# A change to a kernel

A Trainium2 kernel in raw Bass. Each change is traced through the code before it is run; then its result is given, and at the end why.

## The inputs

From the reference program:

~~~python
kernel_name = 'mk_perceiver_d2_seqx_r4_699a8a'
~~~

The reference program's inputs, by name, type and shape:

~~~text
x: float32 [16, 64, 256]
ctx_1024: float32 [16, 1024, 256]
fside_BxS2_0: float32 [16, 1024]
mask_BxS2_bf0: bool [16, 1024]
mask_BxS2_bk0: bool [16, 1024]
L0_xattn_Wq: float32 [256, 256]
L0_xattn_bq: float32 [256]
L0_xattn_Wkv: float32 [256, 512]
L0_xattn_bkv: float32 [512]
L0_xattn_Wout: float32 [256, 256]
L0_xattn_bout: float32 [256]
L0_attn_Wq: float32 [256, 256]
L0_attn_bq: float32 [256]
L0_attn_Wk: float32 [256, 256]
L0_attn_bk: float32 [256]
L0_attn_Wv: float32 [256, 256]
L0_attn_bv: float32 [256]
L0_ffn_w_router: float32 [256, 8]
L0_ffn_w1: float32 [8, 256, 1024]
L0_ffn_w2: float32 [8, 1024, 256]
L0_ffn_bias: float32 [1, 1, 256]
L1_xattn_Wq_w: float32 [256, 256]
L1_xattn_Wq_b: float32 [256]
L1_xattn_Wkv_w: float32 [512, 256]
L1_xattn_Wkv_b: float32 [512]
L1_xattn_out_w: float32 [256, 256]
L1_xattn_out_b: float32 [256]
L1_attn_w_qkv: float32 [256, 768]
L1_attn_w_proj: float32 [256, 256]
L1_attn_b_proj: float32 [256]
L1_ffn_w_gate: float32 [704, 256]
L1_ffn_w_up: float32 [704, 256]
L1_ffn_w_down: float32 [256, 704]
~~~

## The kernel

This version passes the check below. Parts that the changes do not touch are left out, as marked.

~~~python
from contextlib import ExitStack
import numpy as np
import concourse.bass as bass
from concourse import mybir
ALU = mybir.AluOpType
ACT = mybir.ActivationFunctionType
F32 = mybir.dt.float32
F32R = mybir.dt.float32r
U32 = mybir.dt.uint32
U8 = mybir.dt.uint8
AX = mybir.AxisListType.X
P = 128
B, S, D = 16, 64, 256
S2 = 1024
H, HD = 16, 16
T = B * S
NT = T // P
G = D // P
# ... lines 19 to 34 left out
    def __init__(self, eng, sem, base=0):
        self.eng, self.sem, self.base, self.n = eng, sem, base, 0
# ... lines 37 to 44 left out
def take_moments(dve, i, x, stats, moments, added, seen):
    def aggregate(t):
        dve.wait_ge(seen, 2 * t + 1)
        dve.bn_aggr(moments[:, t, :], stats[:, t, :]).then_inc(seen, 1)
    if i:
# ... lines 50 to 56 stand in the diff
        rstd, shifted, power = sb("rstd", [P, NT]), sb("shifted", [P, NT]), sb("power", [P, NT])
        ps = [ctx.enter_context(nc.psum_tensor(f"{tag}_turn{i}", [P, 512], F32)) for i in range(2)]
# ... lines 59 to 64 stand in the diff
            c.add(dve.memset(power[:, :], -0.5))
            c.add(dve.tensor_scalar(shifted[:, :], moments[:, :, 1], EPS, None, ALU.add))
            dve.wait_ge(rooted, 1)
            for i in range(NT):
                dve.tensor_scalar(xn[:, i, :], x[:, i, :], moments[:, i, 0:1], rstd[:, i:i + 1],
                                  ALU.subtract, ALU.mult).then_inc(normed, 1)
        @block.gpsimd
        def _(pool):
            pool.wait_ge(stat_step, 2)
            pool.tensor_tensor(rstd[:, :], shifted[:, :], power[:, :], ALU.pow).then_inc(rooted, 1)
        @block.tensor
        def _(pe):
            for i in range(NT):
                if i % 2 == 0 and i >= 4:
                    pe.wait_ge(copied, i // 2 - 1)
                pe.wait_ge(normed, i + 1)
                for g in range(G):
                    at = (g * 2 + i % 2) * P
                    last = pe.transpose(ps[i // 2 % 2][:, at:at + P], xn[:, i, g * P:(g + 1) * P], ident)
                if i % 2:
                    last.then_inc(turned, 1)
        @block.scalar
        def _(act):
            for j in range(NT // 2):
                act.wait_ge(turned, j + 1)
                out, turned_ = xnT[:, :, j * 2 * P:(j + 1) * 2 * P], ps[j % 2][:, :].rearrange("p (g t) -> p g t", g=G)
                if by_position:
                    batches = 2 * P // S
                    out = xnT[:, :, :].rearrange("p g (s b) -> p g b s", b=B)[:, :, j * batches:(j + 1) * batches, :]
                    turned_ = turned_.rearrange("p g (b s) -> p g b s", s=S)
                act.copy(out, turned_).then_inc(copied, 1)
class First:
    def __init__(self, nc, scope, tag, ctxT, w):
        sb = lambda n, s, d=F32: scope.enter_context(nc.sbuf_tensor(f"{tag}_{n}", s, d))
        sem = lambda n: scope.enter_context(nc.semaphore(f"{tag}_{n}"))
# ... lines 100 to 103 left out
        self.wo = self.wk
        (self.wk_hi, self.wv_hi), (self.wk_lo, self.wv_lo) = ([sb(f"w{k}_{part}", [P, G, D], F32R) for k in "kv"]
                                                              for part in ("hi", "lo"))
        self.bq, self.bk, self.bv, self.bo = (sb(f"b{k}", [P, G if k != "o" else D]) for k in "qkvo")
# ... lines 108 to 110 left out
        self.wo_loaded = sem("wo_loaded")
# ... lines 112 to 116 left out
    def load_queries(self, sp):
        sp.dma_start(self.wq[:, :, :], self.w["wq"]).then_inc(self.q_loaded, 16)
        sp.dma_start(self.bq[:, :], self.w["bq"]).then_inc(self.q_loaded, 16)
        for t, k in ((self.bk, "bk"), (self.bv, "bv"), (self.bo, "bo")):
            sp.dma_start(t[:, :], self.w[k]).then_inc(self.rows_loaded, 16)
    def load_out(self, sp):
        sp.wait_ge(self.w_lo_done, 2)
        sp.dma_start(self.wo[:, :, :], self.w["wo"]).then_inc(self.wo_loaded, 16)
# ... lines 125 to 135 left out
        pool.wait_ge(self.w_hi_done, n + 1)
        pool.tensor_tensor(out[:, :, :], whole[:, :, :], part[:, :, :].bitcast(F32), ALU.subtract).then_inc(self.w_lo_done, 1)
    def rest_of_context(self, pool, piece):
        at = slice(piece * 256, (piece + 1) * 256)
# ... lines 140 to 146 stand in the diff
        psum = lambda n, s: ctx.enter_context(nc.psum_tensor(f"{tag}_{n}", s, F32))
        raw, ctxT = first.raw, first.ctxT
        ctx_hi, ctx_lo = ([of, sb(f"ctx_{k}1", [P, G, S2], F32R)] for k, of in (("hi", first.ctx_hi), ("lo", first.ctx_lo)))
        bias_sb = [sb(f"bias{i}", [P, S2]) for i in range(2)]
# ... lines 151 to 162 left out
        stats, moments, rstd = sb("stats", [P, NT, 6]), sb("moments", [P, NT, 2]), sb("rstd", [P, NT])
        shifted, power = sb("shifted", [P, NT]), sb("power", [P, NT])
        xn_flat = probT[:, 0:2, :, :].rearrange("p a k q -> p (a k q)")
        xn = xn_flat.rearrange("p (i d) -> p i d", i=NT)
        xnT = probT[:, 2:4, :, :].rearrange("p a k q -> p (a k q)").rearrange("p (g t) -> p g t", g=G)
# ... lines 168 to 170 left out
        ps_s = [psum(f"scores{i}", [P, S2]) for i in range(2)]
        ps_t = [psum(f"turn{i}", [P, 4 * P]) for i in range(2)]
        ps_o, ps_p = psum("out", [P, 512]), psum("proj", [P, 512])
        ctx_loaded, q_loaded, rows_loaded = first.ctx_loaded, first.q_loaded, first.rows_loaded
        w_lo_done, hi_done, lo_done = first.w_lo_done, first.hi_done, first.lo_done
        first_q_stored, first_q_loaded = ([sem(f"first_q_{n}{g}") for g in range(G)] for n in ("stored", "loaded"))
        q_stored, stacked_q_loaded = sem("q_stored"), sem("stacked_q_loaded")
        added, seen = sem("added"), sem("seen")
# ... lines 179 to 181 left out
        q_projected, q_step = sem("q_projected"), sem("q_step")
        key_ready, value_ready, key_hi_done, key_lo_done, value_copied = (sem(n) for n in ("key_ready", "value_ready", "key_hi_done", "key_lo_done", "value_copied"))
        qbd_ready, scores_ready, max_ready = sem("qbd_ready"), sem("scores_ready"), sem("max_ready")
        exp_done, inverse_ready, prob_ready = sem("exp_done"), sem("inverse_ready"), sem("prob_ready")
# ... lines 186 to 191 stand in the diff
            masks_loaded, masks_step, rows_stored = sem("masks_loaded"), sem("masks_step"), sem("rows_stored")
            x_loaded, ident_loaded = [sem(f"x_loaded{h}") for h in range(2)], sem("ident_loaded")
        block = ctx.enter_context(nc.Block())
        q_jobs = [(g, c) for c in range(T // 512) for g in range(G)]
        q_banks = [ps_s[1][:, 0:512], ps_s[1][:, 512:1024], ps_p[:, :], ps_o[:, :]]
        first_banks = [ps_s[0][:, 0:512], ps_s[0][:, 512:1024], ps_p[:, :], ps_o[:, :]]
        def batches(eng, body):
            body(0, 0)
            with eng.Fori(0, B // 2 - 2) as k:
                body(2 * k + 1, 1)
                body(2 * k + 2, 0)
            body(B - 3, 1)
            body(B - 2, 0)
            body(B - 1, 1)
# ... lines 206 to 232 left out
        def in_last(b, count):
            return isinstance(b, int) and b >= B - count
        def split_steps(b):
            return (3, 4, 6, 7) if is_first(b) else SPLIT_STEPS
        def loads(b, par):
            return (b - par) * 8 + 16
        @block.sync
        def _(sp):
# ... lines 241 to 256 left out
            def store_queries(n, stored):
                (g, c), at = q_jobs[n], slice(q_jobs[n][1] * 512, q_jobs[n][1] * 512 + 512)
                sp.wait_ge(q_step, 3 * n + 3)
                sp.dma_start(q_rows[0, g * P:(g + 1) * P, at], q_hi(g, c)).then_inc(stored, 16)
                sp.dma_start(q_rows[1, g * P:(g + 1) * P, at], q_lo(g, c)).then_inc(stored, 16)
# ... lines 262 to 267 left out
            def first_keys(n):
                if n % 4 == 0:
                    sp.wait_ge(key_lo_done, n // 2 + 2)
                load_keys(n)
            if start is not None:
# ... lines 273 to 278 left out
                sp.dma_start(ident, start["ident"]).then_inc(ident_loaded, 16)
                sp.dma_start(half_mask[:, :], start["half_mask"]).then_inc(ident_loaded, 16)
# ... lines 281 to 313 left out
            def next_keys(b, g):
                sp.wait_ge(key_lo_done, 4 * b + 6 + 2 * g)
# ... lines 316 to 319 left out
            def body(b, par):
# ... lines 321 to 332 left out
                if not in_last(b, 2):
                    sp.wait_ge(max_ready, 8 * b + 8)
# ... lines 335 to 337 left out
            sp.wait_ge(first.wo_loaded, 16)
# ... lines 339 to 343 left out
        def _(pe):
            def project_key(b, par, piece):
# ... lines 346 to 349 left out
                else:
                    if piece == 0:
                        pe.wait_ge(lo_done, 4 * b + 4)
                    pe.wait_ge(key_lo_done, 4 * b + piece)
# ... lines 354 to 360 left out
            def project_value(b, par, piece):
                if is_first(b):
                    pe.wait_ge(w_lo_done, 2)
                    pe.wait_ge(key_lo_done, piece + 1)
                elif isinstance(b, int) and b == 1 and piece == 0:
                    pe.wait_ge(q_step, 3 * 3 + 1)
                else:
                    pe.wait_ge(value_copied, 4 * b + piece)
                    if piece == 2:
                        pe.wait_ge(out_copied, 2 * b - 1)
                    if piece == 0:
                        pe.wait_ge(out_copied, 2 * b - 2)
# ... lines 373 to 379 left out
            def scores(b, par, n):
# ... lines 381 to 387 left out
                else:
                    pe.wait_ge(max_ready, s - 1)
# ... lines 390 to 394 left out
            def turn(b, n):
                s = 8 * b + n
                pe.wait_ge(prob_ready, s + 1)
                for part in range(2):
                    if not (is_first(b) and n == 0):
                        pe.wait_ge((turn_copied_a, turn_copied_v)[part], s)
                    for k in range(4):
                        kt = part * 4 + k
                        last = pe.transpose(ps_t[part][:, k * P:(k + 1) * P], prob[n % 2][:, kt * P:(kt + 1) * P], ident)
                    last.then_inc(turn_ready, 1)
            def weigh(b, par, g):
                s = 8 * b + 4 * g + 3
                if g == 0:
                    pe.wait_ge(value_copied, 4 * b + (4 if in_last(b, 1) else 6))
                elif not in_last(b, 1):
                    pe.wait_ge(value_copied, 4 * b + 8)
                if not (is_first(b) and g == 0):
                    pe.wait_ge(out_copied, 2 * b + g)
# ... lines 413 to 420 left out
            def turn_tokens(half):
                for j in (2 * half, 2 * half + 1):
                    if half:
                        pe.wait_ge(copied, j - 1)
                    for i in (2 * j, 2 * j + 1):
                        pe.wait_ge(normed, i + 1)
                        for g in range(G):
                            at = (g * 2 + i % 2) * P
                            last = pe.transpose(ps_t[j % 2][:, at:at + P], xn[:, i, g * P:(g + 1) * P], ident)
                    last.then_inc(turned, 1)
            def project_queries(n):
# ... lines 432 to 435 left out
                for k in range(G):
                    last = pe.matmul(q_banks[n], wq[:, k, g * P:(g + 1) * P],
                                     xnT[:, k, c * 512:(c + 1) * 512], start=(k == 0), stop=(k == G - 1))
# ... lines 439 to 441 left out
            if start is not None:
                pe.wait_ge(ident_loaded, 32)
                pe.wait_ge(q_loaded, 32)
            turn_tokens(0)
            for n in range(G):
                project_queries(n)
# ... lines 448 to 453 stand in the diff
                    if is_first(b) and n < G:
# ... lines 455 to 468 stand in the diff
                g, c = piece // 2, piece % 2
                at = slice(c * 512, (c + 1) * 512)
                dve.wait_ge(key_hi_done, 4 * b + piece + 1)
                dve.scalar_tensor_tensor(out=key_lo[:, g, at], in0=key_bank(b, piece)[:, :], scalar=bk[:, g:g + 1],
                                         in1=key_hi[:, g, at].bitcast(F32), op0=ALU.add, op1=ALU.subtract
                                         ).then_inc(key_lo_done, 1)
            def maxima(b, par, n):
                s = 8 * b + n
                if n == 0:
                    dve.wait_ge(bias_loaded[par], loads(b, par))
# ... lines 479 to 482 left out
                dve.tensor_tensor_reduce(negated[n % 2], ps_s[n % 2][:, :], bias_sb[par][:, :], -1.0,
                                         3.0e38, ALU.add, ALU.min, negmax[:, n % 2:n % 2 + 1]).then_inc(max_ready, 1)
# ... lines 485 to 490 left out
            def copy_turn(b, n):
                s = 8 * b + n
                g, j = n // 4, n % 4
                dve.wait_ge(turn_ready, 2 * s + 2)
                if j == 0 and not (is_first(b) and g == 0):
                    dve.wait_ge(pv_done, 2 * b + g)
                dve.tensor_copy(probT[:, j, 4:8, :], ps_t[1][:, :].rearrange("p (k q) -> p k q", k=4)
                                ).then_inc(turn_copied_v, 1)
            def copy_out(b, g):
# ... lines 500 to 503 left out
                dve.scalar_tensor_tensor(out=oT[:, g, bass.ds(b * S, S)], in0=ps_o[:, S:2 * S],
                                         scalar=half_mask[:, 1:2], in1=half[:, :],
                                         op0=ALU.mult, op1=ALU.add).then_inc(out_copied, 1)
            def note(i):
                if start is not None:
                    dve.wait_ge(x_loaded[i // 4], 16)
                if taken is not None:
                    dve.wait_ge(added, 2 * i + 2)
                dve.bn_stats(stats[:, i, :], x[:, i, :]).then_inc(seen, 1)
            def add_taken(i, k):
                if k == 0:
                    dve.wait_ge(taken["loaded"][i // 2], 32)
                else:
                    dve.wait_ge(added, 2 * i + 1)
                dve.scalar_tensor_tensor(out=x[:, i, :], in0=first.home[k][:, i, :], scalar=taken["weight"][:, i, k:k + 1],
                                         in1=x[:, i, :], op0=ALU.mult, op1=ALU.add).then_inc(added, 1)
            def aggregate(i):
                dve.wait_ge(seen, 2 * i + 1)
                dve.bn_aggr(moments[:, i, :], stats[:, i, :]).then_inc(seen, 1)
# ... lines 523 to 534 left out
            def shift(half):
                at = slice(4 * half, 4 * half + 4)
                dve.wait_ge(seen, 8 * half + 8)
                dve.tensor_scalar(shifted[:, at], moments[:, at, 1], EPS, None, ALU.add).then_inc(stat_step, 1)
# ... lines 539 to 594 left out
            def body(b, par):
                for n in range(8):
# ... lines 597 to 604 left out
                    if is_first(b) and n < G:
                        dve.wait_ge(first_q_stored[n], 32)
                    maxima(b, par, n)
                    if is_first(b) and n < G:
# ... lines 609 to 619 stand in the diff
                at = slice(piece * 256, (piece + 1) * 256)
                if piece == 0:
                    act.wait_ge(ctx_loaded, 16 * b + 16)
                    if not (isinstance(b, int) and b < 2):
# ... lines 624 to 639 left out
            def exponentials(b, n):
                s = 8 * b + n
                act.wait_ge(max_ready, s + 1)
# ... lines 643 to 647 left out
            def copy_turn(b, n):
                s = 8 * b + n
                g, j = n // 4, n % 4
                act.wait_ge(turn_ready, 2 * s + 1)
                if j == 0 and not (is_first(b) and g == 0):
                    act.wait_ge(half_weighed, 2 * b + g)
                act.copy(probT[:, j, 0:4, :], ps_t[0][:, :].rearrange("p (k q) -> p k q", k=4)
                         ).then_inc(turn_copied_a, 1)
# ... lines 656 to 683 left out
        def _(pool):
# ... lines 685 to 715 left out
            if start is not None:
# ... lines 717 to 719 left out
            if start is not None:
                pool.wait_ge(ident_loaded, 32)
            pool.wait_ge(normed, NT)
            for piece in range(4):
                if piece == (0 if start is None else 2):
# ... lines 725 to 727 left out
            def body(b, par):
                for n in range(8):
                    divide(b, n)
                    if n in SPREAD_STEPS and not in_last(b, 1):
# ... lines 732 to 772 stand in the diff
        sem = lambda n: ctx.enter_context(nc.semaphore(f"{tag}_{n}"))
        qk = [sb(f"qk{i}", [P, 2, H, HD]) for i in range(2)]
        straight, swapped = sb("straight", [P, 2, H, HD]), sb("swapped", [P, 2, H, HD])
        roped = [sb(f"roped{i}", [P, 2 * D]) for i in range(2)]
        ps_qk = [ctx.enter_context(nc.psum_tensor(f"{tag}_qk_ps{i}", [P, 2 * D], F32)) for i in range(2)]
        ps_v = [ctx.enter_context(nc.psum_tensor(f"{tag}_v_ps{i}", [P, D], F32)) for i in range(2)]
        ps_t = [ctx.enter_context(nc.psum_tensor(f"{tag}_t_ps{i}", [P, 2 * D], F32)) for i in range(2)]
        projected, qk_copied, v_copied = sem("projected"), sem("qk_copied"), sem("v_copied")
        rotated, summed, turned, turn_copied = sem("rotated"), sem("summed"), sem("turned"), sem("turn_copied")
        cleared = sem("cleared")
        block = ctx.enter_context(nc.Block())
        @block.sync
        def _(sp):
            if zero is not None:
                out, in_, zeroed = zero
                sp.dma_start(out, in_).then_inc(zeroed, 16)
        @block.gpsimd
        def _(pool):
            if b_row is None:
                for parity in range(2):
                    pool.memset(value[parity][:, :, :], 0.0).then_inc(cleared, 1)
        @block.tensor
        def _(pe):
            def turn(i):
                pe.wait_ge(summed, i + 1)
                if i >= 2:
                    pe.wait_ge(turn_copied, i - 1)
                for c in range(4):
                    last = pe.transpose(ps_t[i % 2][:, c * P:(c + 1) * P], roped[i % 2][:, c * P:(c + 1) * P], ident)
                last.then_inc(turned, 1)
            for i in range(NT):
                if i >= 2:
                    pe.wait_ge(qk_copied, i - 1)
                    pe.wait_ge(v_copied, (2 if b_row is None else 1) * (i - 1))
                for k in range(G):
                    pe.matmul(ps_qk[i % 2][:, :], xnT[:, k, i * P:(i + 1) * P], wqkv[:, k, 0:2 * D],
                              start=(k == 0), stop=(k == G - 1))
                for k in range(G):
                    last = pe.matmul(ps_v[i % 2][:, :], xnT[:, k, i * P:(i + 1) * P], wqkv[:, k, 2 * D:3 * D],
                                     start=(k == 0), stop=(k == G - 1))
                last.then_inc(projected, 1)
                if i:
                    turn(i - 1)
            turn(NT - 1)
        @block.scalar
        def _(act):
            def copy_turn(i):
                act.wait_ge(turned, i + 1)
                act.copy(qkT[:, :, i * P:(i + 1) * P], ps_t[i % 2][:, :].rearrange("p (c t) -> p c t", c=4)
                         ).then_inc(turn_copied, 1)
            for i in range(NT):
                if b_row is None:
                    act.wait_ge(projected, i + 1)
                    act.wait_ge(cleared, 2)
                    for parity in range(2):
                        own = lambda t: t.rearrange("p (h e) -> p h e", e=2 * HD)[:, :, parity * HD:(parity + 1) * HD]
                        act.copy(own(value[parity][:, i, :]), own(ps_v[i % 2][:, :])).then_inc(v_copied, 1)
                if i:
                    copy_turn(i - 1)
            copy_turn(NT - 1)
        @block.vector
        def _(dve):
            for i in range(NT):
                x = qk[i % 2]
                flat = x[:, :, :, :].rearrange("p c h d -> p (c h d)")
                dve.wait_ge(projected, i + 1)
                if b_row is None:
                    dve.tensor_copy(flat, ps_qk[i % 2][:, :]).then_inc(qk_copied, 1)
                else:
                    dve.tensor_tensor(flat, ps_qk[i % 2][:, :], b_row[:, 0:2 * D], ALU.add).then_inc(qk_copied, 1)
# ... lines 843 to 860 left out
def self_block(nc, tag, qkT, value, queries, causal, plus_one, quarter_mask, half_mask, ident, oT, ahead=None):
    with ExitStack() as ctx:
        sb = lambda n, s: ctx.enter_context(nc.sbuf_tensor(f"{tag}_{n}", s, F32))
        sem = lambda n: ctx.enter_context(nc.semaphore(f"{tag}_{n}"))
        psum = lambda n, s: ctx.enter_context(nc.psum_tensor(f"{tag}_{n}", s, F32))
        units = P // queries
        by_position = queries == B
# ... lines 868 to 892 left out
        pv_done, half_ready, out_copied = sem("pv_done"), sem("half_ready"), sem("out_copied")
        projected, biased, joined, seen_by_norm = sem("projected"), sem("biased"), sem("joined"), sem("seen_by_norm")
        stat_step, rooted = sem("stat_step"), sem("rooted")
        block = ctx.enter_context(nc.Block())
        @block.tensor
        def _(pe):
# ... lines 899 to 904 left out
            def scores(i):
# ... lines 906 to 909 left out
                for g in range(G):
                    for u in range(units):
                        keys = slice(i * P + u * queries, i * P + (u + 1) * queries)
                        for r in range(P // rows_of):
                            rows = slice(r * rows_of, (r + 1) * rows_of)
                            seen = seen_of(a)[rows, g * units + u, :] if by_position else seen_of(a)[:, r, g * units + u, :]
                            last = pe.matmul(seen, qbd[a][rows, g, u, :, :], qkT[rows, G + g, keys], start=True, stop=True)
                last.then_inc(scores_ready, 1)
            def turn(i):
                if ahead is not None and i == NT - 1:
                    pe.wait_ge(last_prob_ready, 1)
                else:
                    pe.wait_ge(prob_ready, i + 1)
                if i:
                    pe.wait_ge(turn_copied, i)
                flat = prob[i % 3][:, :, :].rearrange("p m k -> p (m k)")
                for n in range(blocks):
                    last = pe.transpose(ps_t[:, n, :], flat[:, n * P:(n + 1) * P], ident)
                last.then_inc(turn_ready, 1)
            def weigh(i):
# ... lines 930 to 933 left out
                for g in range(G):
                    if by_position:
                        for t in range(4):
                            for r in range(4):
                                tokens, own = slice(32 * t, 32 * t + 32), slice(32 * r, 32 * r + 32)
                                last = pe.matmul(out[own, t, g, :, :], value[tokens, i, g * P + 32 * r:g * P + 32 * r + 32],
                                                 probT[a][tokens, g, 2 * r:2 * r + 2, :, :], start=True, stop=True)
                    else:
                        for parity in range(2):
                            for u in range(units):
                                for r in range(4):
                                    tokens, own = slice(S * u, S * u + S), slice(32 * r, 32 * r + 32)
# ... lines 946 to 961 left out
        def _(dve):
# ... lines 963 to 968 left out
            def shift(i):
                a = i % 2
                seen = seen_of(a)
# ... lines 972 to 974 left out
                if causal is not None:
                    seen = looked[a][:, :, :]
# ... lines 977 to 998 left out
            def join(i):
                dve.wait_ge(projected, i + 1)
                dve.wait_ge(biased, i + 1)
                dve.tensor_tensor(ahead.x[:, i, :], ahead.x[:, i, :], score_banks[0][:, i, 0:D], ALU.add).then_inc(joined, 1)
                dve.wait_ge(joined, i + 1)
                dve.bn_stats(ahead.stats[:, i, :], ahead.x[:, i, :]).then_inc(seen_by_norm, 1)
                dve.wait_ge(seen_by_norm, 2 * i + 1)
                dve.bn_aggr(ahead.moments[:, i, :], ahead.stats[:, i, :]).then_inc(seen_by_norm, 1)
# ... lines 1007 to 1048 left out
        def _(act):
# ... lines 1050 to 1055 left out
            def copy_turn(i):
                act.wait_ge(turn_ready, i + 1)
                if i >= 2:
                    act.wait_ge(pv_done, i - 1)
                act.copy(probT[i % 2][:, :, :, :].rearrange("p n a q -> p n (a q)"), ps_t[:, :, :]).then_inc(turn_copied, 1)
# ... lines 1061 to 1109 left out
def add_turned_block(nc, tag, aT, ident, x, moments, loads):
    with ExitStack() as ctx:
        ps = [ctx.enter_context(nc.psum_tensor(f"{tag}_b{i}", [P, D], F32)) for i in range(2)]
        ready = ctx.enter_context(nc.semaphore(f"{tag}_b_ready"))
        added, seen = (ctx.enter_context(nc.semaphore(f"{tag}_b_{n}")) for n in ("added", "seen"))
        stats = ctx.enter_context(nc.sbuf_tensor(f"{tag}_stats", [P, NT, 6], F32))
        loaded = ctx.enter_context(nc.semaphore(f"{tag}_b_loaded"))
        block = ctx.enter_context(nc.Block())
        @block.sync
        def _(sp):
            for out, in_ in loads:
                sp.dma_start(out, in_).then_inc(loaded, 16)
            sp.wait_ge(loaded, 16 * len(loads))
        @block.tensor
        def _(pe):
            for i in range(NT):
                if i >= 2:
                    pe.wait_ge(added, i - 1)
                for g in range(G):
                    last = pe.transpose(ps[i % 2][:, g * P:(g + 1) * P], aT[:, g, i * P:(i + 1) * P], ident)
                last.then_inc(ready, 1)
        @block.vector
        def _(dve):
            for i in range(NT):
                dve.wait_ge(ready, i + 1)
                dve.tensor_tensor(x[:, i, :], x[:, i, :], ps[i % 2][:, :], ALU.add).then_inc(added, 1)
                take_moments(dve, i, x, stats, moments, added, seen)
            take_moments(dve, NT, x, stats, moments, added, seen)
            dve.wait_ge(seen, 2 * NT)
def route_block(nc, tag, xn, xnT, w_router, rank_from, before, all_ones, places, columns, ids, weight, gather_at, scatter_at,
                stored_rows, loads):
    with ExitStack() as ctx:
        sb = lambda n, s, d=F32: ctx.enter_context(nc.sbuf_tensor(f"{tag}_{n}", s, d))
        sem = lambda n: ctx.enter_context(nc.semaphore(f"{tag}_{n}"))
        logit, score, rest, same, key = (sb(n, [P, NT, E]) for n in ("logit", "score", "rest", "same", "key"))
        chosen = [sb(f"chosen{k}", [P, NT, E]) for k in range(2)]
        either, earlier, fits, row = (sb(n, [P, NT, E]) for n in ("either", "earlier", "fits", "row"))
        top, best, total = sb("top", [P, NT]), sb("best", [P, NT]), sb("total", [P, NT])
        at, ok, spill = sb("at", [P, NT, 2]), sb("ok", [P, NT, 2]), sb("spill", [P, NT, 2])
# ... lines 1149 to 1157 left out
        loaded, rows_stored = sem("loaded"), sem("rows_stored")
        block = ctx.enter_context(nc.Block())
        wide = lambda t: t.unsqueeze(2).to_broadcast([P, NT, E])
        @block.sync
        def _(sp):
            sp.dma_start(stored_rows.rearrange("(i p) d -> p i d", p=P), xn[:, :, :]).then_inc(rows_stored, 16)
            for out, in_ in loads:
                sp.dma_start(out, in_).then_inc(loaded, 16)
            sp.wait_ge(rows_stored, 16)
            sp.wait_ge(loaded, 16 * len(loads))
        @block.tensor
        def _(pe):
            for i in range(NT):
                for k in range(G):
                    last = pe.matmul(ps_l[:, i, :], xnT[:, k, i * P:(i + 1) * P], w_router[:, k, :],
                                     start=(k == 0), stop=(k == G - 1))
            last.then_inc(logits_ready, 1)
            pe.wait_ge(counted, 1)
            pe.matmul(ps_r[:, :, :], before, either[:, :, :], start=True, stop=False)
            pe.matmul(ps_r[:, :, :], all_ones, earlier[:, :, :], start=False, stop=True).then_inc(ranks_ready, 1)
            pe.wait_ge(marked, 2)
            for n in range(2 * NT):
                last = pe.matmul(ps_m[:, :, :], in_place[:, n, :], marks[:, n, :, :], start=(n == 0), stop=(n == 2 * NT - 1))
            last.then_inc(table_ready, 1)
        @block.scalar
        def _(act):
            act.wait_ge(shifted, 1)
            act.activation(score[:, :, :], logit[:, :, :], ACT.Exp).then_inc(exp_done, 1)
# ... lines 1186 to 1241 left out
def expert_weights(sb, w1, w2):
    up, down = ([sb(f"{n}{i}_sb", [P, k, m]) for i in range(2)] for n, k, m in (("up", G, FF), ("down", FF // P, D)))
    loads = [(t[e][:, :, :], w[e].rearrange("(c p) d -> p c d", p=P)) for e in range(2) for t, w in ((up, w1), (down, w2))]
    return up, down, loads
def experts_block(nc, tag, stored_rows, gather_at, scatter_at, w1, w2, up, down, ident, results, zeroed, b_row, x, fp4,
                  first, taken_loaded, result):
    with ExitStack() as ctx:
        sb = lambda n, s, d=F32: ctx.enter_context(nc.sbuf_tensor(f"{tag}_{n}", s, d))
        sem = lambda n: ctx.enter_context(nc.semaphore(f"{tag}_{n}"))
        psum = lambda n, s: ctx.enter_context(nc.psum_tensor(f"{tag}_{n}", s, F32))
# ... lines 1252 to 1267 left out
        block = ctx.enter_context(nc.Block())
        @block.sync
        def _(sp):
            for e in range(2, E):
                sp.wait_ge(up_divided, PIECES * (e - 1))
                sp.dma_start(up[e % 2][:, :, :], w1[e].rearrange("(g p) f -> p g f", p=P)).then_inc(up_loaded[e % 2], 16)
                sp.wait_ge(result_ready, CT * (e - 1))
                sp.dma_start(down[e % 2][:, :, :], w2[e].rearrange("(c p) d -> p c d", p=P)).then_inc(weights_loaded[e % 2], 16)
            first.load_keys(sp)
            first.load_queries(sp)
            for e in range(E):
                sp.wait_ge(scattered[e], 16 * CT)
            for j in range(NT // 2):
                for k in range(2):
                    sp.dma_start(first.home[k][:, 2 * j:2 * j + 2, :],
                                 results.rearrange("(k j i p) d -> k j p i d", k=2, i=2, p=P)[k, j]).then_inc(taken_loaded[j], 16)
        @block.tensor
        def _(pe):
            def turn(e):
                pe.wait_ge(gathered[e], 16 * CT)
                if e:
                    pe.wait_ge(turn_copied, e)
                for g in range(G):
                    for c in range(CT):
                        last = pe.transpose(ps_t[:, g, c * P:(c + 1) * P], rows[e % 3][:, c, g * P:(g + 1) * P], ident)
                last.then_inc(turned, 1)
# ... lines 1294 to 1460 left out
        at = slice(0, x.shape[-1])
# ... lines 1462 to 1483 left out
        self.w, self.b_row, self.x, self.moments = w, b_row, x, moments
        self.stats, self.rstd, self.shifted, self.half_power = (sb(f"ahead_{n}", [P, NT] + more) for n, more in (
            ("stats", [6]), ("rstd", []), ("shifted", []), ("half_power", [])))
def gated_block(nc, tag, aT, ahead, gate_upT, downT, ident, out):
    with ExitStack() as ctx:
        sb = lambda n, s: ctx.enter_context(nc.sbuf_tensor(f"{tag}_{n}", s, F32))
        sem = lambda n: ctx.enter_context(nc.semaphore(f"{tag}_{n}"))
        psum = lambda n, s: ctx.enter_context(nc.psum_tensor(f"{tag}_{n}", s, F32))
# ... lines 1492 to 1497 left out
        w, x, moments, stats, rstd, shifted, power_ = (ahead.w, ahead.x, ahead.moments, ahead.stats, ahead.rstd,
                                                       ahead.shifted, ahead.half_power)
        DONE = NT // 2
        xn, xqT = sb("xn", [P, NT, D]), sb("xqT", [P, G, T])
# ... lines 1502 to 1510 left out
        ps_p = [ps_t[i][:, 0:2, :].rearrange("p c q -> p (c q)") for i in range(2)]
        projected, joined, seen = sem("projected"), sem("joined"), sem("seen")
# ... lines 1513 to 1517 left out
        down_ready, added, stored = sem("down_ready"), sem("added"), sem("stored")
        block = ctx.enter_context(nc.Block())
# ... lines 1520 to 1522 left out
        def _(pe):
# ... lines 1524 to 1549 left out
            def turn(i, h):
                if i < NT - 1:
                    pe.wait_ge(quantized, i + 1)
                else:
                    pe.wait_ge(last_quantized, h + 1)
                if i:
                    pe.wait_ge(turn_copied, 2 * i + h - 1)
                else:
                    pe.wait_ge(joined, NT - DONE)
                for c, m in chunks[h]:
                    last = pe.transpose(ps_t[h][0:m, c - 3 * h, :], hidden[i % HIDDEN][:, c * P:c * P + m], ident)
                last.then_inc(turned, 1)
# ... lines 1562 to 1593 left out
        def _(act):
# ... lines 1595 to 1600 left out
            def copy_turn(i, h):
                act.wait_ge(turned, 2 * i + h + 1)
                if i >= 2:
                    act.wait_ge(down_ready, i - 1)
                whole = [c for c, m in chunks[h] if m == P]
                last = act.copy(hiddenT[i % 2][:, whole[0]:whole[-1] + 1, :], ps_t[h][:, 0:len(whole), :])
                c, m = chunks[h][-1]
                if m < P:
                    last = act.copy(hiddenT[i % 2][0:m, c, :], ps_t[h][0:m, len(whole), :])
                last.then_inc(turn_copied, 1)
# ... lines 1611 to 1629 left out
        def _(dve):
            c = Chain(dve, step)
            def join(i):
                dve.wait_ge(projected, i - DONE + 1)
                dve.tensor_tensor(x[:, i, :], x[:, i, :], ps_p[i % 2], ALU.add).then_inc(joined, 1)
                dve.wait_ge(joined, i - DONE + 1)
                dve.bn_stats(stats[:, i, :], x[:, i, :]).then_inc(seen, 1)
                dve.wait_ge(seen, 2 * (i - DONE) + 1)
                dve.bn_aggr(moments[:, i, :], stats[:, i, :]).then_inc(seen, 1)
            def shift(pair):
                at = slice(2 * pair, 2 * pair + 2)
                dve.wait_ge(seen, 4 * (pair - DONE // 2) + 4)
                dve.tensor_scalar(shifted[:, at], moments[:, at, 1], EPS, None, ALU.add).then_inc(stat_step, 1)
# ... lines 1643 to 1687 left out
            def add(i):
                dve.wait_ge(down_ready, i + 1)
                dve.tensor_tensor(x[:, i, :], x[:, i, :], ps_y[:, :], ALU.add).then_inc(added, 1)
# ... lines 1691 to 1722 left out
        def _(pool):
            def root(pair):
                at = slice(2 * pair, 2 * pair + 2)
                pool.wait_ge(stat_step, pair - DONE // 2 + 1)
                pool.tensor_tensor(rstd[:, at], shifted[:, at], power_[:, at], ALU.pow).then_inc(rooted, 1)
            root(2)
            root(3)
        @block.sync
        def _(sp):
            for i in range(NT):
                sp.wait_ge(added, i + 1)
                sp.dma_start(out.rearrange("(i p) d -> i p d", p=P)[i], x[:, i, :]).then_inc(stored, 16)
            sp.wait_ge(stored, 16 * NT)
# ... lines 1736 to 1739 left out
        def _(pool):
            first = 0
            for i in range(1, len(used) + 1):
                if i == len(used) or used[i] != used[i - 1] + 1:
                    pool.sem_clear(range(used[first], used[i - 1] + 1))
                    first = i
def perceiver(nc, io, out):
    with ExitStack() as ctx:
        scope = [ctx]
        def sb(name, shape, dt=F32):
            return scope[-1].enter_context(nc.sbuf_tensor(name, shape, dt))
        dram = lambda n, s: nc.dram_tensor(n, s, F32).ap()
        wide = lambda name: io[name].to_broadcast([P, io[name].shape[-1]])
        by_rows = lambda name: io[name].rearrange("(g p) d -> p g d", p=P)
        x, oT = sb("x", [P, NT, D]), sb("oT", [P, G, T])
        ident, half_mask = sb("ident", [P, P]), sb("half_mask", [P, 2])
        moments = sb("moments", [P, NT, 2])
        bias_rows = [dram(f"bias_rows{i}", [B, S2]) for i in range(2)]
        stored_rows, results = dram("stored_rows", [T, D]), dram("results", [2 * T, D])
        zeroed = ctx.enter_context(nc.semaphore("zeroed"))
        gate_upT, downT = sb("gate_upT", [P, G, 2 * GU]), sb("downT", [P, len(GatedWeights.TAILS), D])
        weight = sb("weight", [P, NT, 2])
        taken_loaded = [ctx.enter_context(nc.semaphore(f"taken_loaded{i}")) for i in range(NT // 2)]
        eye = ident[:, :]
        def first_of(n, scope_):
            w = {k: by_rows(f"cross{n}_{k}") for k in ("wq", "wk", "wv", "wo")}
# ... lines 1766 to 1774 stand in the diff
                wqkv, tables = sb(f"self{n}_w", [P, G, 3 * D]), sb(f"self{n}_tables", [P, 2, 2, HD])
                causal = sb("causal_sb", [P, B]) if n == 0 else None
                quarter_mask = sb("quarter_mask_sb", [P, 4]) if n == 0 else None
                xn, xnT = sb(f"self{n}_xn", [P, NT, D]), sb(f"self{n}_xnT", [P, G, T])
                qkT = sb(f"self{n}_qkT", [P, 4, T])
                value = sb("self0_value", [P, NT, D]) if n == 0 else [sb(f"self1_value{i}", [P, NT, D]) for i in range(2)]
                rows = sb(f"self{n}_row", [P, 3 * D if n == 0 else D])
                loads = [(wqkv[:, :, :], by_rows(f"self{n}_wqkv")), (tables[:, :, :, :], io["tables"][:, n]),
                         (rows[:, :], wide(f"self{n}_b"))]
                if n == 0:
                    loads.append((quarter_mask[:, :], io["quarter_mask"]))
                    loads.append((causal[:, :], io["causal"]))
                else:
# ... lines 1788 to 1795 stand in the diff
                           quarter_mask, half_mask, eye, oT, ahead)
                recycle_semaphores(nc)
                if n == 1:
                    gated_block(nc, "gated", oT, ahead, gate_upT, downT, eye, out)
                scope.pop()
        def experts(finish_last, first, result):
            with ExitStack() as own:
                scope.append(own)
                w_router, rank_from = sb("w_router_sb", [P, G, E]), sb("rank_from_sb", [P, NT, E])
                before, all_ones, b_row = sb("before_sb", [P, P]), sb("ones_sb", [P, P]), sb("moe_b_sb", [P, D])
# ... lines 1806 to 1808 left out
                up, down, loads = expert_weights(sb, io["moe_w1"], io["moe_w2"])
                inner = own.enter_context(ExitStack())
                scope.append(inner)
                xn, xnT = sb("moe_xn", [P, NT, D]), sb("moe_xnT", [P, G, T])
                finish_last([(fp4.gate_up[:, :, :], by_rows("gate_up")), (fp4.down[:, :, :], by_rows("down")), (w_router[:, :, :], by_rows("w_router")), (rank_from[:, :, :], io["rank_from"]),
                        (before[:, :], io["before"]), (all_ones[:, :], io["all_ones"]), (b_row[:, :], wide("moe_b")),
# ... lines 1815 to 1865 left out
def kernel(**inputs):
# ... lines 1867 to 1895 left out
    io = {k[3:]: nc.dram_tensor(k, v.shape, mybir.dt.from_np(v.dtype), kind="ExternalInput").ap()
# ... lines 1897 to 1901 left out
~~~

## The check

Each version is built for the chip and then run in the instruction-level simulator with its race detector on. The run must end, and the outputs must be finite and agree with the reference within bounds. A version can fail by a data race, a semaphore race, a deadlock, NaN or inf, wrong values, a read of memory that it has not written, or a refusal by the build. The simulator fills memory that was never written with NaN and refuses most reads of bytes that still belong to an earlier tile.

## Change 1, to the kernel above

~~~diff
--- before.py
+++ after.py
@@ -50,7 +50,7 @@
         dve.wait_ge(added, i)
         dve.bn_stats(stats[:, i - 1, :], x[:, i - 1, :]).then_inc(seen, 1)
         aggregate(i - 1)
-def normalize_block(nc, tag, moments, x, xn, xnT, ident, by_position=False):
+def normalize_block(nc, tag, moments, x, xn, xnT, ident, by_position=False, loaded=None):
     with ExitStack() as ctx:
         sb = lambda n, s: ctx.enter_context(nc.sbuf_tensor(f"{tag}_{n}", s, F32))
         sem = lambda n: ctx.enter_context(nc.semaphore(f"{tag}_{n}"))
@@ -59,6 +59,10 @@
         stat_step, rooted, normed = sem("stat_step"), sem("rooted"), sem("normed")
         turned, copied = sem("turned"), sem("copied")
         block = ctx.enter_context(nc.Block())
+        if loaded is not None:
+            @block.sync
+            def _(sp):
+                sp.wait_ge(*loaded)
         @block.vector
         def _(dve):
             c = Chain(dve, stat_step)
@@ -140,7 +144,7 @@
         pool.wait_ge(self.hi_done, piece + 1)
         pool.tensor_tensor(self.ctx_lo[:, :, at], self.raw[:, :, at], self.ctx_hi[:, :, at].bitcast(F32), ALU.subtract
                            ).then_inc(self.lo_done, 1)
-def cross_block(nc, tag, first, bias_rows, q_rows, x, half_mask, ident, oT, start=None, taken=None):
+def cross_block(nc, tag, first, bias_rows, q_rows, x, half_mask, ident, oT, moments_out, start=None, taken=None):
     with ExitStack() as ctx:
         sb = lambda n, s, d=F32: ctx.enter_context(nc.sbuf_tensor(f"{tag}_{n}", s, d))
         sem = lambda n: ctx.enter_context(nc.semaphore(f"{tag}_{n}"))
@@ -186,6 +190,9 @@
         turn_ready, turn_copied_a, turn_copied_v = sem("turn_ready"), sem("turn_copied_a"), sem("turn_copied_v")
         half_weighed = sem("half_weighed")
         pv_done, half_ready, out_copied = sem("pv_done"), sem("half_ready"), sem("out_copied")
+        projected, biased, joined, seen_out = sem("projected"), sem("biased"), sem("joined"), sem("seen_out")
+        y_banks = [ps_p[:, 0:D], ps_p[:, D:2 * D], ps_s[0][:, 0:D], ps_s[0][:, D:2 * D], ps_s[0][:, 2 * D:3 * D],
+                   ps_s[1][:, 0:D], ps_s[1][:, D:2 * D]]
         if start is not None:
             away, at_key = (sb(n, [B, S2], U8) for n in ("away", "at_key"))
             row0, row1, side = first.negated[0:B, 0, :], first.negated[0:B, 1, :], prob[1][0:B, :]
@@ -448,6 +455,17 @@
             for piece in range(4):
                 project_value(0, 0, piece)
             turn_tokens(1)
+            def project_out(i):
+                pe.wait_ge(first.wo_loaded, 16)
+                pe.wait_ge(out_copied, 4 * i + 4)
+                if i < 2:
+                    pe.wait_ge(key_lo_done, 4 * B)
+                else:
+                    pe.wait_ge(max_ready, 8 * B - (1 if i < 5 else 0))
+                for k in range(G):
+                    last = pe.matmul(y_banks[i], oT[:, k, i * P:(i + 1) * P], first.wo[:, k, :],
+                                     start=(k == 0), stop=(k == G - 1))
+                last.then_inc(projected, 1)
             def body(b, par):
                 for n in range(8):
                     scores(b, par, n)
@@ -455,14 +473,21 @@
                         project_queries(G + n)
                     two_before(turn, b, n)
                     project_at(b, par, n, project_key, project_value)
+                    if in_last(b, 1) and n in (2, 4):
+                        project_out(n // 2 - 1)
                     if n == 5:
                         weigh(b, par, 0)
                     if n == 1 and not is_first(b):
                         weigh(b - 1, 1 - par, 1)
             batches(pe, body)
-            for n in (6, 7):
-                turn(B - 1, n)
+            project_out(2)
+            project_out(3)
+            turn(B - 1, 6)
+            project_out(4)
+            turn(B - 1, 7)
+            project_out(5)
             weigh(B - 1, 1, 1)
+            project_out(6)
         @block.vector
         def _(dve):
             def rest_key(b, par, piece):
@@ -609,11 +634,25 @@
                         split_queries(G + n)
                     two_before(copy_turn, b, n)
                     taken_at(b, par, n, rest_key, lambda b, par, piece: None)
+            def join(i):
+                dve.wait_ge(projected, i + 1)
+                dve.wait_ge(biased, i + 1)
+                dve.tensor_tensor(x[:, i, :], x[:, i, :], y_banks[i], ALU.add).then_inc(joined, 1)
+                dve.wait_ge(joined, i + 1)
+                dve.bn_stats(stats[:, i, :], x[:, i, :]).then_inc(seen_out, 1)
+                dve.wait_ge(seen_out, 2 * i + 1)
+                dve.bn_aggr(moments_out[:, i, :], stats[:, i, :]).then_inc(seen_out, 1)
             batches(dve, body)
             invert(B - 1, 7)
-            for n in (6, 7):
-                copy_turn(B - 1, n)
+            join(0)
+            copy_turn(B - 1, 6)
+            join(1)
+            copy_turn(B - 1, 7)
+            join(2)
+            join(3)
             copy_out(B - 1, 1)
+            for i in range(4, NT - 1):
+                join(i)
         @block.scalar
         def _(act):
             def split_hi(b, par, piece):
@@ -732,41 +771,34 @@
                         spread(b + 1, 1 - par, SPREAD_STEPS.index(n))
                     if n in split_steps(b) and not in_last(b, 2):
                         split_lo(b + 2, par, split_steps(b).index(n))
+                    if in_last(b, 1):
+                        pool.tensor_tensor(x[:, n, :], x[:, n, :], first.bo[:, :], ALU.add).then_inc(biased, 1)
             batches(pool, body)
-def project_block(nc, tag, aT, w, b_row, x, moments, loads):
+def project_block(nc, tag, aT, w, x, moments, loads, loaded):
+    i = NT - 1
     with ExitStack() as ctx:
-        ps = [ctx.enter_context(nc.psum_tensor(f"{tag}_y{i}", [P, D], F32)) for i in range(2)]
-        stats = ctx.enter_context(nc.sbuf_tensor(f"{tag}_stats", [P, NT, 6], F32))
-        ready, biased, added, seen, loaded = (ctx.enter_context(nc.semaphore(f"{tag}_y_{n}"))
-                                              for n in ("ready", "biased", "added", "seen", "loaded"))
+        ps = ctx.enter_context(nc.psum_tensor(f"{tag}_y", [P, D], F32))
+        stats = ctx.enter_context(nc.sbuf_tensor(f"{tag}_stats", [P, 6], F32))
+        ready, added, seen = (ctx.enter_context(nc.semaphore(f"{tag}_y_{n}")) for n in ("ready", "added", "seen"))
         block = ctx.enter_context(nc.Block())
         @block.sync
         def _(sp):
             for out, in_ in loads:
                 sp.dma_start(out, in_).then_inc(loaded, 16)
-            sp.wait_ge(loaded, 16 * len(loads))
-        @block.gpsimd
-        def _(pool):
-            for i in range(NT):
-                pool.tensor_tensor(x[:, i, :], x[:, i, :], b_row, ALU.add).then_inc(biased, 1)
         @block.tensor
         def _(pe):
-            for i in range(NT):
-                if i >= 2:
-                    pe.wait_ge(added, i - 1)
-                for k in range(G):
-                    last = pe.matmul(ps[i % 2][:, :], aT[:, k, i * P:(i + 1) * P], w[:, k, :],
-                                     start=(k == 0), stop=(k == G - 1))
-                last.then_inc(ready, 1)
+            for k in range(G):
+                last = pe.matmul(ps[:, :], aT[:, k, i * P:(i + 1) * P], w[:, k, :], start=(k == 0), stop=(k == G - 1))
+            last.then_inc(ready, 1)
         @block.vector
         def _(dve):
-            for i in range(NT):
-                dve.wait_ge(ready, i + 1)
-                dve.wait_ge(biased, i + 1)
-                dve.tensor_tensor(x[:, i, :], x[:, i, :], ps[i % 2][:, :], ALU.add).then_inc(added, 1)
-                take_moments(dve, i, x, stats, moments, added, seen)
-            take_moments(dve, NT, x, stats, moments, added, seen)
-            dve.wait_ge(seen, 2 * NT)
+            dve.wait_ge(ready, 1)
+            dve.tensor_tensor(x[:, i, :], x[:, i, :], ps[:, :], ALU.add).then_inc(added, 1)
+            dve.wait_ge(added, 1)
+            dve.bn_stats(stats[:, :], x[:, i, :]).then_inc(seen, 1)
+            dve.wait_ge(seen, 1)
+            dve.bn_aggr(moments[:, i, :], stats[:, :]).then_inc(seen, 1)
+            dve.wait_ge(seen, 2)
 def rope_block(nc, tag, xnT, wqkv, b_row, cos, sin, halves, ident, qkT, value, zero=None):
     with ExitStack() as ctx:
         sb = lambda n, s: ctx.enter_context(nc.sbuf_tensor(f"{tag}_{n}", s, F32))
@@ -1766,9 +1798,9 @@
             w.update({k: io[f"cross{n}_{k}"] for k in ("bq", "bk", "bv")}, bo=wide(f"cross{n}_bo"))
             return First(nc, scope_, f"cross{n}", io["ctxT"], w)
         def cross(n, first, start=None, taken=None):
-            cross_block(nc, f"cross{n}", first, bias_rows[n], dram(f"q_rows{n}", [2, D, T]), x, half_mask, eye, oT, start, taken)
+            cross_block(nc, f"cross{n}", first, bias_rows[n], dram(f"q_rows{n}", [2, D, T]), x, half_mask, eye, oT, moments, start, taken)
             recycle_semaphores(nc)
-            attend(n, lambda loads: project_block(nc, f"cross{n}_proj", oT, first.wo, first.bo[:, :], x, moments, loads))
+            attend(n, lambda loads, loaded: project_block(nc, f"cross{n}_proj", oT, first.wo, x, moments, loads, loaded))
         def attend(n, finish_last):
             with ExitStack() as own:
                 scope.append(own)
@@ -1788,8 +1820,9 @@
                     last = sb("self1_wp_sb", [P, G, D])
                     loads.append((last[:, :, :], by_rows("self1_wp")))
                 ahead = Ahead(sb, last, rows[:, :], x, moments) if n == 1 else None
-                finish_last(loads)
-                normalize_block(nc, f"self{n}_norm", moments, x, xn, xnT, eye, n == 0)
+                loaded = own.enter_context(nc.semaphore(f"self{n}_loaded"))
+                finish_last(loads, loaded)
+                normalize_block(nc, f"self{n}_norm", moments, x, xn, xnT, eye, n == 0, (loaded, 16 * len(loads)))
                 rope_block(nc, f"self{n}_rope", xnT, wqkv, rows if n == 0 else None, tables[:, 0], tables[:, 1], n == 0,
                            eye, qkT, value, (results, io["zero_row"].to_broadcast([2 * T, D]), zeroed) if n == 0 else None)
                 self_block(nc, f"self{n}_att", qkT, value, B if n == 0 else S, causal[:, :] if n == 0 else None, n == 0,
~~~

### Trace

1. Hunks in order.
 - `normalize_block` takes `loaded` and gains an SP wait on it.
 - `cross_block` takes `moments_out`.
 - It adds semaphores `projected, biased, joined, seen_out`, and `y_banks` over `ps_p`, `ps_s[0]` and `ps_s[1]`.
 - PE gains `project_out(0..6)`. DVE gains `join(0..6)`. Pool adds `first.bo` to all eight tiles of x in the last batch.
 - `project_block` shrinks to tile 7, with one PSUM tensor, and loses its load wait.
 - `cross` and `attend` pass `moments` and a new semaphore `loaded`.

2. Does the load wait still precede use? `project_block` issues each DMA with `.then_inc(loaded, 16)`. The next block runs `sp.wait_ge(*loaded)` with `16 * len(loads)`, the full total. The destinations `wqkv`, `tables`, `rows` and others are not operands of `normalize_block`, which touches moments, x, xn and xnT. `rope_block` and `self_block` read them after that block. The total is exact, so sharing one semaphore among the loads is safe. `loaded` is allocated in `own`, so it outlives both blocks, and no `recycle_semaphores` stands between them. The body of that function is partly left out. The printed `zeroed` is likewise held across blocks.

3. Are the oT columns ready? Tile i holds tokens 128i to 128i+127, which are batches 2i and 2i+1. `copy_out` increments `out_copied` once per (b, g), so both batches need 4i+4. For i = 0 the wait is 4, for i = 1 it is 8, and for i = 6 it is 28 (batches 12 and 13). During batch 15 PE issues `weigh(14, .., 1)` at n = 1, so the count reaches 30. These waits are satisfiable. Tile 7 needs batch 15 and stays in `project_block`, after the block ends.

4. Who writes wo? `load_out` fills it and increments `wo_loaded`, and PE waits for 16. `bo` comes by the third DMA on `rows_loaded`. The lines that wait on that semaphore are left out. Any valid use of `bk` needs all 48, because an intermediate value does not identify a DMA, and Pool's divide of the last batch depends on DVE work that follows those uses.

5. Is the bias ordered with x? Pool passed `pool.wait_ge(normed, NT)` long before, so the early normalization reads of x are over. In body(15) Pool adds bo to x[:, n] for n = 0..7. `join(i)` waits `biased >= i + 1`. Tile 7 gets its bias in this block and its product in the next, once each. All Pool operands are in SBUF, which is legal.

6. Deadlock around the tail? DVE: invert(15,7), join(0), copy_turn(6), join(1), copy_turn(7), join(2), join(3), copy_out, join(4..6). PE: out(2), out(3), turn(6), out(4), turn(7), out(5), weigh, out(6). join(0) needs `projected` 1, issued at n = 2. turn(7) needs `turn_copied_v` 127, from copy_turn(6), which follows only join(0). weigh needs the n = 7 copies, which precede join(2). join(2) needs 3, join(3) needs 4, join(4) needs 5, all already issued. join(6) needs 7, issued after weigh, whose result copy_out does not tie to any join. No cycle appears.

7. `ps_p` for outputs 0 and 1. `key_lo_done >= 64` is the last key split. out(1) at n = 4 starts a new group in the same bank. By the Trainium skill's PSUM page a starting matmul clears written bits, not data, so the finished output 0 stays intact. Can join(0) read while out(1) writes? join(0) follows maxima(15,7), which needs the scores of n = 7, issued by PE after out(1). The TensorE page says matmuls complete in program order. No overlap occurs.

8. `ps_s[0]` for outputs 2, 3 and 4. `max_ready >= 127` is reached by maxima of s = 126 (n = 6, buffer 0). Outputs 2 and 3 occupy columns 0:256 and 256:512, which is bank 0; output 4 lies at 512:768, bank 1. join(2) follows DVE's copy_turn(7), which waits `turn_ready` 256, from turn(7). PE issued outputs 3 and 4 before turn(7). So join(2) cannot meet out(3).

9. `ps_s[1]` for outputs 5 and 6. `max_ready >= 128` releases the old scores. Columns are `0:D` and `D:2*D`, i.e. bytes 0 to 1023 and 1024 to 2047, the same 2 KiB bank and all four quadrants. PE issues out(5), then weigh(15,1), then out(6). join(5) waits only `projected >= 6`, met by out(5), and `biased >= 6`. The preceding copy_out waits for the weigh, which comes before out(6). join(4) waits for 5.

10. Is there any edge from out(6) to join(5), or back? The wait for `projected >= 7` stands in join(6), after join(5) has been issued. out(6) waits `wo_loaded`, `out_copied >= 28` and `max_ready >= 128`, none of which depends on join(5). So DVE may read columns 0:256 of that bank while PE writes columns 256:512. The PSUM page says such access by two engines collides even at disjoint columns, and that the guard must be by bank and quadrant. The bytes are disjoint, so only a bank-level check sees it. join(2), join(3) and join(4) delay DVE by several operations, so the actual overlap may be avoided in time.

11. Remaining places. `join` waits for `joined` and `seen_out` between its dependent operations: 2i+1 is right, since each join adds two. The last `bn_aggr` has no trailing wait, yet copy_out had none either and PE read oT in the following block, so the block end carries completion. In `project_block` the single tile waits 1, 1, 1 and 2, all matching its increments. Its PSUM and stats use shrink.

12. Weighing: counts, values and progress hold. The one open place is join(5) reading `ps_s[1][:, 0:D]` against project_out(6) writing `ps_s[1][:, D:2 * D]` in the same bank with no ordering. The forecast is a PSUM bank conflict reported as a data race, with real doubt because the bytes differ and timing probably separates them.

Verdict before the run: it fails with a data race (chance of passing: 48 in 100).

### Result

The version failed with a data race.

~~~text
PsumBankConflict: PSUM bank conflict (core 0): DVE READ(cross0_scores1) and the earlier PE WRITE(cross0_scores1) both use PSUM bank 2, partitions 0-31, and nothing orders them: the earlier instruction is PE instruction #3494 and engine DVE is only synchronized with PE instructions through #3492.
Prior Instruction I-2331 :  PE Matmult out=[dt.float32@cross0_scores1_set+256:[[1024, 128], [1, 256]]] in=[dt.float32@cross0_wk_set+256:[[512, 128], [1, 256]], dt.float32@oT_set+1792:[[2048, 128], [1, 128]]] start_tensor_calc=False stop_tensor_calc=True tile_size=(128, 128) tile_position=(0, 0)  update:S[cross0_projected]++1
Current Instruction I-3191 : DVE TensorTensor wait:S[cross0_biased]>=6 out=[dt.float32@x_set+1280:[[2048, 128], [1, 256]]] in=[dt.float32@x_set+1280:[[2048, 128], [1, 256]], dt.float32@cross0_scores1_set:[[1024, 128], [1, 256]]] op=AluOpType.add  update:S[cross0_joined]++1
~~~

## Trying a fix

Step 10 found it: I-2331 is `project_out(6)`, by `oT` offset 1792, writing `cross0_scores1` from column 256; I-3191 is `join(5)`, by `x` offset 1280 and `biased` 6, reading columns 0:256. Both use bank 2, and DVE is synchronized only through #3492, before #3494.

~~~diff
--- before.py
+++ after.py
@@ -193,5 +193,5 @@
         projected, biased, joined, seen_out = sem("projected"), sem("biased"), sem("joined"), sem("seen_out")
         y_banks = [ps_p[:, 0:D], ps_p[:, D:2 * D], ps_s[0][:, 0:D], ps_s[0][:, D:2 * D], ps_s[0][:, 2 * D:3 * D],
-                   ps_s[1][:, 0:D], ps_s[1][:, D:2 * D]]
+                   ps_s[1][:, 0:D], ps_s[1][:, 2 * D:3 * D]]
         if start is not None:
             away, at_key = (sb(n, [B, S2], U8) for n in ("away", "at_key"))
~~~

Output 6 moves to columns 512:768, the other bank of `ps_s[1]`, while `join(5)` reads the first. `max_ready` 128 already frees both banks, and no count or allocation changes. The pairs in `ps_p` and in bank 0 of `ps_s[0]` are ordered by the scores and by turn 7. The remaining risk is a hidden fault in left-out lines, such as the wait for `bo`, or in the shared `loaded` semaphore; that risk looks small. Chance of passing: 88 in 100.

The patched version passed the check.

The run confirms that the pair is gone and that the check finds no second fault behind it; the patched version was not run on a chip. The patch cures the fault: no later PE write enters the bank that `join(5)` reads, and no wait or overlap is given up. The forecast that `ps_p` is "ordered by the scores" rests on left-out lines of `maxima`. No other printed place needs mending.

## Why change 1 failed

The rule is in the Trainium skill's PSUM page: two engines must not use one bank and quadrant at the same time, even at disjoint columns, so semaphores must guard PSUM by bank and quadrant. By that page a chip would be harmed if the accesses met: `PSUM_COLLISION`, status 1004 and mostly wrong read data. Whether they would meet was not tried on a chip. Before the change, outputs alternated between two PSUM tensors, and PE waited for `added` before it reused one.

The trace in hindsight. The forecast before the run was right. Step 9 found the shared bank, and step 10 decided it by showing no edge between the write and the read. The patched version passed with that bank split as its only change.

One clause of step 6 is wrong as worded: it says that `copy_out` ties the result of `weigh` to no join, but `copy_out` stands before `join(4)` to `join(6)` in DVE's order, as step 9 uses. The finding of no cycle stands. Step 10's remark that three joins "delay DVE by several operations" was a guess about timing. After the `weigh` that `copy_out` most likely waits for, only `copy_out` and `join(4)` surely stand before `join(5)`. The checker judged order, which settles the doubt that held the odds near even.

Step 4 rested on left-out waits for `rows_loaded`, step 7 on the left-out `scores_ready` wait in `maxima` and on the left-out `key_bank`, and step 9 on the left-out wait in `copy_out`. Step 11's claim that the block end carries completion rested on unseen code.

To carry over. When two engines use one PSUM tensor, convert each slice to its 2 KiB bank and its 32-partition quadrants. For each pair of accesses by different engines that shares a bank and a quadrant, reads included, check that semaphores order one after the other, whichever columns they use.
